# Software pipelining of the layernorm/split stage and of the FFN epilogue: vector work and stores moved to later trips or earlier in the same trip

A Trainium2 kernel in raw Bass, reviewed for correctness before it was run.

## The reference

~~~python
import numpy as np
import jax
import jax.numpy as jnp
def _softmax(x, axis=-1):
    return jax.nn.softmax(x, axis=axis)
def _gelu(x):
    return jax.nn.gelu(x, approximate=True)
def _silu(x):
    return jax.nn.silu(x)
def _sigmoid(x):
    return jax.nn.sigmoid(x)
def _layernorm(x, axis=-1, eps=1e-05):
    m = jnp.mean(x, axis=axis, keepdims=True)
    v = jnp.var(x, axis=axis, keepdims=True)
    return (x - m) / jnp.sqrt(v + eps)
def _scatter_add(tgt, idx, src, axis=0):
    return tgt.at[idx].add(src)
def _segment_sum(src, seg, n):
    return jax.ops.segment_sum(src, seg, n)
kernel_name = 'mk_xattn_ffn_d1_seqx_r2_380688'
def setup_inputs(seed: int=0):
    np.random.seed(seed)
    _w = jnp.asarray
    def _rec_inputs():
        import jax
        import jax.numpy as jnp
        _rk = jax.random.key(seed)
        x = 7.22e-05 + 1 * jax.random.normal(jax.random.fold_in(_rk, 1), (8, 512, 1024), jnp.float32)
        _lenS = 512 - jax.random.randint(jax.random.fold_in(_rk, 7), (8,), 0, max(1, 512 // 4) + 1, jnp.int32)
        _lenS2 = 512 - jax.random.randint(jax.random.fold_in(_rk, 8), (8,), 0, max(1, 512 // 4) + 1, jnp.int32)
        _ctx_512P = jax.random.normal(jax.random.fold_in(_rk, 11), (8, 16, 256), jnp.float32)
        _ctx_512c = jax.random.dirichlet(jax.random.fold_in(_rk, 511), 0.3 * jnp.ones((16,), jnp.float32), (8, 512))
        _ctx_512t = jnp.einsum('bsk,bkd->bsd', _ctx_512c, _ctx_512P)
        _ctx_512t = _ctx_512t * jax.lax.rsqrt(jnp.mean(jnp.square(_ctx_512t)) + 1e-12) * 0.953939
        ctx_512 = -0.000514642 + 1.00011 * (_ctx_512t + 0.3 * jax.random.normal(jax.random.fold_in(_rk, 611), (8, 512, 256), jnp.float32))
        return (x, ctx_512)
    x, ctx_512 = _rec_inputs()
    def _L0_xattn_setup():
        import jax, jax.numpy as jnp
        import numpy as np
        import math
        NUM_Q_HEADS = 32
        NUM_KV_HEADS = 8
        key = jax.random.key(seed)
        k1, k2, k3 = jax.random.split(key, 3)
        B, S, E = (2, 1024, 1024)
        kv_E = NUM_KV_HEADS * (E // NUM_Q_HEADS)
        q = jax.random.normal(k1, (B, S, E), dtype=jnp.float32)
        k = jax.random.normal(k2, (B, S, kv_E), dtype=jnp.float32)
        v = jax.random.normal(k3, (B, S, kv_E), dtype=jnp.float32)
        return {'q': q, 'k': k, 'v': v}
    _L0_xattn_all = _L0_xattn_setup()
    _L0_xattn_in = {k: v for k, v in _L0_xattn_all.items() if k in ()}
    del _L0_xattn_all
    def _L0_ffn_setup():
        import jax, jax.numpy as jnp
        import numpy as np
        B, T, D = (4, 512, 1024)
        N, S, H = (8, 8, 8)
        ETA = 1.0
        key = jax.random.key(seed)
        ks = jax.random.split(key, 9)
        return {'x': jax.random.normal(ks[0], (B, T, D), jnp.float32), 'select_weight': jax.random.normal(ks[1], (N, D, S), jnp.float32) / D, 'select_mean_diff': jax.random.normal(ks[2], (N, D), jnp.float32) / D, 'imp_center': jax.random.normal(ks[3], (N,), jnp.float32), 'imp_slope': jax.random.normal(ks[4], (N,), jnp.float32) * 5.0, 'lora_update': jax.random.normal(ks[5], (N, D, H), jnp.float32) * 0.02, 'lora_degen': jax.random.normal(ks[6], (N, D, H), jnp.float32) * 0.02, 'bias_w': jax.random.normal(ks[7], (N, D), jnp.float32) * 0.02, 'debias_w': jax.random.normal(ks[8], (N, D), jnp.float32) * 0.02}
    _L0_ffn_all = _L0_ffn_setup()
    _L0_ffn_in = {k: v for k, v in _L0_ffn_all.items() if k in ('select_weight', 'select_mean_diff', 'imp_center', 'imp_slope', 'lora_update', 'lora_degen', 'bias_w', 'debias_w')}
    del _L0_ffn_all
    return {'x': x, 'ctx_512': ctx_512, 'L0_ffn_select_weight': _L0_ffn_in['select_weight'], 'L0_ffn_select_mean_diff': _L0_ffn_in['select_mean_diff'], 'L0_ffn_imp_center': _L0_ffn_in['imp_center'], 'L0_ffn_imp_slope': _L0_ffn_in['imp_slope'], 'L0_ffn_lora_update': _L0_ffn_in['lora_update'], 'L0_ffn_lora_degen': _L0_ffn_in['lora_degen'], 'L0_ffn_bias_w': _L0_ffn_in['bias_w'], 'L0_ffn_debias_w': _L0_ffn_in['debias_w']}
def reference(x, ctx_512, L0_ffn_select_weight, L0_ffn_select_mean_diff, L0_ffn_imp_center, L0_ffn_imp_slope, L0_ffn_lora_update, L0_ffn_lora_degen, L0_ffn_bias_w, L0_ffn_debias_w):
    import jax
    import jax.numpy as jnp
    def _L0_xattn_ref(q, k, v):
        import jax, jax.numpy as jnp
        import numpy as np
        import math
        NUM_Q_HEADS = 32
        NUM_KV_HEADS = 8
        B, S, E = q.shape
        H, KV = (NUM_Q_HEADS, NUM_KV_HEADS)
        D = E // H
        G = H // KV
        scale = math.sqrt(D)
        qh = q.reshape(B, S, KV, G, D).transpose(0, 2, 3, 1, 4)
        kh = k.reshape(B, S, KV, D).transpose(0, 2, 1, 3)
        vh = v.reshape(B, S, KV, D).transpose(0, 2, 1, 3)
        scores = jnp.einsum('bkgsd,bktd->bkgst', qh, kh) / scale
        weights = jax.nn.softmax(scores, axis=-1)
        out = jnp.einsum('bkgst,bktd->bkgsd', weights, vh)
        return out.transpose(0, 3, 1, 2, 4).reshape(B, S, E)
    def _L0_ffn_ref(x, select_weight, select_mean_diff, imp_center, imp_slope, lora_update, lora_degen, bias_w, debias_w):
        import jax, jax.numpy as jnp
        import numpy as np
        B, T, D = (4, 512, 1024)
        N, S, H = (8, 8, 8)
        ETA = 1.0
        x_diff = x[:, None, :, :] - select_mean_diff[None, :, None, :]
        x_diff = x_diff / jnp.linalg.norm(x_diff, axis=3, keepdims=True)
        cont = jnp.einsum('nds,bntd->bnts', select_weight, x_diff) ** 2
        score = cont.sum(axis=-1)
        gate = jax.nn.sigmoid(imp_slope[None, :, None] * (score - imp_center[None, :, None]))
        sel_scale = gate.max(axis=1)[..., None]
        sel_idx = gate.argmax(axis=1)
        debias = jnp.take(debias_w, sel_idx, axis=0)
        bias = jnp.take(bias_w, sel_idx, axis=0)
        upd = jnp.take(lora_update, sel_idx, axis=0)
        dgn = jnp.take(lora_degen, sel_idx, axis=0)
        x_debias = x - debias
        mod_x = jnp.einsum('btdh,btd->bth', upd, x_debias)
        degen_up = jnp.einsum('btdh,bth->btd', dgn, mod_x)
        mod_x_bias = ETA * (bias + degen_up)
        return (1.0 - sel_scale) * x + sel_scale * mod_x_bias
    x = x + _L0_xattn_ref(_layernorm(x, axis=-1), ctx_512, ctx_512)
    x = x + _L0_ffn_ref(_layernorm(x, axis=-1), L0_ffn_select_weight, L0_ffn_select_mean_diff, L0_ffn_imp_center, L0_ffn_imp_slope, L0_ffn_lora_update, L0_ffn_lora_degen, L0_ffn_bias_w, L0_ffn_debias_w)
    return x
_drawn_inputs = setup_inputs
def setup_inputs(seed=0):
    import zlib
    import numpy as np
    out = dict(_drawn_inputs(seed))
    spreads = {}
    factors = {'L0_ffn_bias_w': 3.508, 'L0_ffn_debias_w': 64.0}
    for name, (base, spread) in spreads.items():
        noise = np.random.default_rng([zlib.crc32(name.encode()), seed]).standard_normal(out[name].shape)
        drawn = base * np.exp(spread * noise) if base else spread * noise
        out[name] = jnp.asarray(drawn.astype(out[name].dtype))
    for name, factor in factors.items():
        out[name] = (out[name] * factor).astype(out[name].dtype)
    return out
~~~

## The kernel before

This version passed the check below.

Parts that the change does not touch are left out, as marked.

~~~python
import concourse.bass as bass
from concourse import mybir
from contextlib import ExitStack
def xattn_ffn(nc: bass.Bass, x, ctx_in, sel_w, sel_mu, imp_center, imp_slope, lora_up, lora_dn,
              bias_w, debias_w, out):
    f32, f16 = mybir.dt.float32, mybir.dt.float16
    ALU = mybir.AluOpType
    ACT = mybir.ActivationFunctionType
    AX = mybir.AxisListType
    P = 128
    B, S, E = x.shape
    CE = ctx_in.shape[2]
    D = 32
    KV = CE // D
    G = E // D // KV
    ST = S // P
    CB = CE // P
    NX, _, NS = sel_w.shape
    EC = E // P
    UNITS = B * KV
    TILES = B * ST
    EPS = 1e-5
    UP = 16.0
    EXP_SCALE = 1.0 / (UP * UP * D ** 0.5)
    SHIFT_UNIT = 4096.0
    NP3 = 3 * D
    STACK = NP3 + 2
    NE = NX * NS
    WC = 2 * NE + NX
    assert G * D == P and S == 512 and NE + NX <= P
    q_scr = nc.dram_tensor("q_split", [B, 2, KV, P, S], f16, kind="Internal").ap()
    k_scr = nc.dram_tensor("k_split", [B, 2, CB, P, S], f16, kind="Internal").ap()
    m_scr = nc.dram_tensor("row_shift", [UNITS, 2, G, S], f16, kind="Internal").ap()
    y_scr = nc.dram_tensor("attended", [B, S, E], f32, kind="Internal").ap()
    def wait(eng, sem, count):
        if not isinstance(count, int) or count > 0:
            eng.wait_ge(sem, count)
    with ExitStack() as keep:
        sem = lambda name: keep.enter_context(nc.semaphore(name))
        ident = keep.enter_context(nc.sbuf_tensor("ident", [P, P], f32))
        ones = keep.enter_context(nc.sbuf_tensor("ones", [P, P], f32))
        power = keep.enter_context(nc.sbuf_tensor("power", [P, 1], f32))
        consts_set, ident_set = sem("consts_set"), sem("ident_set")
        with ExitStack() as own:
            sb = lambda name, shape, dt: own.enter_context(nc.sbuf_tensor(name, shape, dt))
            xin = sb("xin", [P, 2, E], f32)
            cin = sb("cin", [P, 2, CE], f32)
            xn = sb("xn", [P, 2, E], f32)
            stats = sb("stats", [P, 2, 2, 6], f32)
            mv = sb("mv", [P, 2, 2], f32)
            var_eps = sb("var_eps", [P, 2], f32)
            rstd = sb("rstd", [P, 2], f32)
            q_parts = sb("q_parts", [P, 2, 2, KV, 2 * P], f16)
            k_parts = sb("k_parts", [P, 2, 2, CB, 2 * P], f16)
            q_ps = own.enter_context(nc.psum_tensor("q_ps", [P, 2, KV, P], f32))
            k_ps = own.enter_context(nc.psum_tensor("k_ps", [P, 2, 4, P], f32))
            x_in = [sem("x_in0"), sem("x_in1")]
            split_out = [sem("split_out0"), sem("split_out1")]
            stats_done, mv_done, var_ready = sem("stats_done"), sem("mv_done"), sem("var_ready")
            rstd_done, xn_done = sem("rstd_done"), sem("xn_done")
            turned, high_done, low_done = sem("turned"), sem("high_done"), sem("low_done")
            block = own.enter_context(nc.Block())
            def batches(eng, body):
                body(0)
                with eng.Fori(1, B) as b:
                    body(b)
            @block.sync
            def _(sp):
                def load(b, t):
                    n = ST * b + t
                    wait(sp, xn_done, n - 1)
                    wait(sp, turned, n - 1)
                    sp.dma_start(xin[:, t % 2, :], x[bass.ds(b, 1), t * P:(t + 1) * P, :]
                                 .rearrange("o p e -> (o p) e")).then_inc(x_in[t % 2], 16)
                    sp.dma_start(cin[:, t % 2, :], ctx_in[bass.ds(b, 1), t * P:(t + 1) * P, :]
                                 .rearrange("o p e -> (o p) e")).then_inc(x_in[t % 2], 16)
                def store(b, pair):
                    n = ST * b + 2 * pair
                    wait(sp, low_done, 2 * n + 4)
                    cols = slice(2 * pair * P, (2 * pair + 2) * P)
                    sp.dma_start(q_scr[bass.ds(b, 1), :, :, :, cols].rearrange("o l h p s -> p (o l h) s"),
                                 q_parts[:, pair].rearrange("p l h s -> p (l h) s")
                                 ).then_inc(split_out[pair], 16)
                    sp.dma_start(k_scr[bass.ds(b, 1), :, :, :, cols].rearrange("o l h p s -> p (o l h) s"),
                                 k_parts[:, pair].rearrange("p l h s -> p (l h) s")
                                 ).then_inc(split_out[pair], 16)
                def body(b):
                    for t in range(ST):
                        load(b, t)
                        if t == 2:
                            store(b, 0)
                    store(b, 1)
                batches(sp, body)
                for pair in range(2):
                    sp.wait_ge(split_out[pair], 32 * B)
            @block.gpsimd
            def _(pool):
                pool.memset(ident[:], 0.0).then_inc(ident_set, 1)
                pool.memset(ones[:], 1.0).then_inc(consts_set, 1)
                pool.memset(power[:], -0.5).then_inc(consts_set, 1)
                pool.wait_ge(ident_set, 1)
                pool.affine_select(out=ident[:], in_=ident[:], compare_op=ALU.not_equal, fill=1.0,
                                   base=0, pattern=[[-1, P]], channel_multiplier=1
                                   ).then_inc(consts_set, 1)
                pool.wait_ge(consts_set, 3)
                def body(b):
                    for t in range(ST):
                        n, k = ST * b + t, t % 2
                        wait(pool, var_ready, n + 1)
                        wait(pool, xn_done, n - 1)
                        pool.tensor_tensor(rstd[:, k:k + 1], var_eps[:, k:k + 1], power[:], ALU.pow
                                           ).then_inc(rstd_done, 1)
                batches(pool, body)
            @block.vector
            def _(dve):
                def low(out, ps, high, n, which):
                    wait(dve, high_done, 2 * n + 1 + which)
                    dve.scalar_tensor_tensor(out=out, in0=ps, scalar=UP, in1=high, op0=ALU.mult,
                                             op1=ALU.subtract).then_inc(low_done, 1)
                def body(b):
                    for t in range(ST):
                        n, k, pair, half = ST * b + t, t % 2, t // 2, t % 2
                        dve.wait_ge(x_in[k], 32 * (2 * b + t // 2 + 1))
                        dve.bn_stats(stats[:, k, 0, :], xin[:, k, 0:512])
                        dve.bn_stats(stats[:, k, 1, :], xin[:, k, 512:1024]).then_inc(stats_done, 1)
                        dve.wait_ge(stats_done, n + 1)
                        dve.bn_aggr(mv[:, k, :], stats[:, k]).then_inc(mv_done, 1)
                        dve.wait_ge(mv_done, n + 1)
                        dve.tensor_scalar_add(var_eps[:, k:k + 1], mv[:, k, 1:2], EPS
                                              ).then_inc(var_ready, 1)
                        dve.wait_ge(rstd_done, n + 1)
                        wait(dve, turned, n - 1)
                        dve.tensor_scalar(xn[:, k, :], xin[:, k, :], mv[:, k, 0:1], rstd[:, k:k + 1],
                                          ALU.subtract, ALU.mult).then_inc(xn_done, 1)
                        cols = slice(half * P, (half + 1) * P)
                        low(q_parts[:, pair, 1, :, cols], q_ps[:, k], q_parts[:, pair, 0, :, cols], n, 0)
                        low(k_parts[:, pair, 1, :, cols], k_ps[:, k, 0:CB], k_parts[:, pair, 0, :, cols], n, 1)
                batches(dve, body)
            @block.tensor
            def _(pe):
                pe.wait_ge(consts_set, 3)
                def body(b):
                    for t in range(ST):
                        n, k = ST * b + t, t % 2
                        pe.wait_ge(xn_done, n + 1)
                        wait(pe, low_done, 2 * n - 2)
                        for h in range(KV):
                            pe.transpose(q_ps[:, k, h, :], xn[:, k, h * P:(h + 1) * P], ident[:])
                        for c in range(CB):
                            last = pe.transpose(k_ps[:, k, c, :], cin[:, k, c * P:(c + 1) * P], ident[:])
                        last.then_inc(turned, 1)
                batches(pe, body)
            @block.scalar
            def _(act):
                def body(b):
                    for t in range(ST):
                        n, k, pair, half = ST * b + t, t % 2, t // 2, t % 2
                        cols = slice(half * P, (half + 1) * P)
                        act.wait_ge(turned, n + 1)
                        if half == 0:
                            wait(act, split_out[pair], 32 * b)
                        act.activation(q_parts[:, pair, 0, :, cols], q_ps[:, k], ACT.Copy, scale=UP
                                       ).then_inc(high_done, 1)
                        act.activation(k_parts[:, pair, 0, :, cols], k_ps[:, k, 0:CB], ACT.Copy, scale=UP
                                       ).then_inc(high_done, 1)
                batches(act, body)
        with ExitStack() as own2:
            sb2 = lambda name, shape, dt: own2.enter_context(nc.sbuf_tensor(name, shape, dt))
            q_stack = sb2("q_stack", [STACK, 2, G, S], f16)
            k_stack = sb2("k_stack", [STACK, 2, S], f16)
            stacks_set = sem("stacks_set")
            def load_stack(sp, b, h, k, arrived):
                of_q = q_scr[bass.ds(b, 1), :, bass.ds(h, 1), :, :].rearrange(
                    "o l c (g d) s -> d (o c l) g s", d=D)
                for row, part in enumerate((0, 0, 1)):
                    sp.dma_start(q_stack[row * D:(row + 1) * D, k], of_q[:, part]).then_inc(arrived, 16)
                of_k = k_scr[bass.ds(b, 1), :, bass.ds(h // (P // D), 1), bass.ds(h % (P // D) * D, D), :]
                of_k = of_k.rearrange("o l c d s -> d (o c l) s")
                for row, part in enumerate((0, 1, 0)):
                    sp.dma_start(k_stack[row * D:(row + 1) * D, k], of_k[:, part]).then_inc(arrived, 16)
            def pairs(eng, body):
                for k in range(2):
                    body(k, k, 0, k)
                with eng.Fori(1, UNITS // 2) as j:
                    for k in range(2):
                        body(2 * j + k, k, j // (KV // 2), j % (KV // 2) * 2 + k)
            with ExitStack() as own:
                sb = lambda name, shape, dt: own.enter_context(nc.sbuf_tensor(name, shape, dt))
                row_max = sb("row_max", [P, 2, G * ST], f32)
                shift = sb("shift", [G * ST, 2, 2, P], f16)
                NCH = G * ST // 2
                s_ps = own.enter_context(nc.psum_tensor("s_ps", [P, 2, 2, S], f32))
                m_ps = own.enter_context(nc.psum_tensor("m_ps", [G * ST, 2, 512], f32))
                m_in = [sem("m_in0"), sem("m_in1")]
                m_out = [sem("m_out0"), sem("m_out1")]
                scored, reduced, max_turned = sem("scored"), sem("reduced"), sem("max_turned")
                shift_high, shift_low = sem("shift_high"), sem("shift_low")
                block = own.enter_context(nc.Block())
                @block.gpsimd
                def _(pool):
                    pool.memset(k_stack[NP3:STACK], SHIFT_UNIT).then_inc(stacks_set, 1)
                @block.sync
                def _(sp):
                    def store(u, k):
                        wait(sp, shift_low, u + 1)
                        sp.dma_start(m_scr[bass.ds(u, 1)].rearrange("o l g (t s) -> (g t) (o l) s", t=ST),
                                     shift[:, k]).then_inc(m_out[k], 16)
                    def body(u, k, b, h):
                        wait(sp, scored, NCH * (u - 1))
                        load_stack(sp, b, h, k, m_in[k])
                        if not isinstance(u, int) or u >= 2:
                            store(u - 2, k)
                    pairs(sp, body)
                    for k in range(2):
                        store(UNITS - 2 + k, k)
                    for k in range(2):
                        sp.wait_ge(m_out[k], 16 * (UNITS // 2))
                @block.tensor
                def _(pe):
                    def turn_max(u, k):
                        wait(pe, reduced, NCH * (u + 1))
                        wait(pe, shift_low, u - 1)
                        pe.transpose(m_ps[:, k, 0:P], row_max[:, k, :], ident[:]).then_inc(max_turned, 1)
                    def body(u, k, b, h):
                        wait(pe, m_in[k], 96 * ((u - k) // 2 + 1))
                        for c in range(NCH):
# ... lines 227 to 232 left out
                            last.then_inc(scored, 1)
                            if c == 1 and (not isinstance(u, int) or u >= 1):
                                turn_max(u - 1, 1 - k)
                    pairs(pe, body)
                    turn_max(UNITS - 1, 1)
                @block.vector
                def _(dve):
                    def low(u, k):
                        wait(dve, shift_high, u + 1)
                        dve.scalar_tensor_tensor(out=shift[:, k, 1, :], in0=m_ps[:, k, 0:P],
                                                 scalar=-1.0 / SHIFT_UNIT, in1=shift[:, k, 0, :],
                                                 op0=ALU.mult, op1=ALU.subtract).then_inc(shift_low, 1)
                    def body(u, k, b, h):
                        wait(dve, max_turned, u - 1)
                        for c in range(NCH):
                            wait(dve, scored, NCH * u + c + 1)
                            dve.reduce_max(row_max[:, k, 2 * c:2 * c + 2], s_ps[:, c % 2], AX.X
                                           ).then_inc(reduced, 1)
                            if c == 4 and (not isinstance(u, int) or u >= 1):
                                low(u - 1, 1 - k)
                    pairs(dve, body)
                    low(UNITS - 1, 1)
                @block.scalar
                def _(act):
# ... lines 257 to 262 left out
            with ExitStack() as own:
                sb = lambda name, shape, dt: own.enter_context(nc.sbuf_tensor(name, shape, dt))
# ... lines 265 to 276 left out
                NCH = ST * G // 2
                RING = 3
                s_ps = own.enter_context(nc.psum_tensor("st_ps", [P, RING, 2, S], f32))
                o_ps = own.enter_context(nc.psum_tensor("o_ps", [P, S], f32))
                dt_ps = own.enter_context(nc.psum_tensor("dt_ps", [P, S], f32))
# ... lines 282 to 291 left out
                CYCLE = 6
                def units(eng, body, start=0, lag=0):
# ... lines 294 to 299 left out
                    for u in range(UNITS // CYCLE * CYCLE, UNITS):
                        body(u, u % CYCLE, u // KV, u % KV)
                at_least = lambda u, least: not isinstance(u, int) or u >= least
                @block.sync
                def _(sp):
                    def store(u, k, b, h):
                        wait(sp, res_added, u + 1)
                        sp.dma_start(y_scr[bass.ds(b, 1), :, bass.ds(h * P, P)]
# ... lines 308 to 313 left out
                    def body(u, k, b, h):
# ... lines 315 to 324 left out
                        if at_least(u, 3):
                            store(u - 3, k + 3, (u - 3) // KV, (u - 3) % KV)
                    units(sp, body)
                    load_res(UNITS - 1, UNITS - 1, B - 1, KV - 1)
                    for u in range(UNITS - 3, UNITS):
                        store(u, u, u // KV, u % KV)
                    for s in range(2):
                        sp.wait_ge(a_out[s], 16 * (UNITS // 2))
                @block.tensor
                def _(pe):
# ... lines 335 to 371 left out
                    def body(u, k, b, h):
                        more = not isinstance(u, int) or u < UNITS - 1
                        if more:
                            arrived(u + 1, k + 1)
                        for t in range(ST):
                            if more:
                                score(u + 1, k + 1, 2 * t)
                                score(u + 1, k + 1, 2 * t + 1)
                            if t == 0 and at_least(u, 1):
                                denominators(u - 1)
                            if t == ST - 1 and at_least(u, 1):
                                turn_out(u - 1)
                            weigh(u, k, t)
# ... lines 385 to 466 left out
        with ExitStack() as own:
            sb = lambda name, shape, dt: own.enter_context(nc.sbuf_tensor(name, shape, dt))
            SLOTS = 3
# ... lines 470 to 481 left out
            rank = sb("rank", [P, NX], f32)
            xa = sb("xa", [P, SLOTS, E], f32)
            y = sb("y", [P, SLOTS, E], f32)
            yT = sb("yT", [P, EC, P], f32)
            xy = sb("xy", [P, E], f32)
            x_out = sb("x_out", [P, SLOTS, E], f32)
            mixT = sb("mixT", [P, P], f32)
            mix = sb("mix", [P, SLOTS, P], f32)
            stats = sb("stats3", [P, 2, 6], f32)
            mv = sb("mv3", [P, SLOTS, 2], f32)
            var_eps = sb("var_eps3", [P, 1], f32)
            rstd = sb("rstd3", [P, SLOTS], f32)
            y_sq = sb("y_sq", [P, SLOTS], f32)
            diff = sb("diff", [P, 2 * NE], f32)
            sq = sb("sq", [P, NE], f32)
            small = sb("small", [P, 12, NX], f32)
            z_e = sb("z_e", [P, NX], f32)
            keep_x = sb("keep_x", [P, SLOTS], f32)
            y_ps = own.enter_context(nc.psum_tensor("y_ps", [P, EC, P], f32))
            z_ps = own.enter_context(nc.psum_tensor("z_ps", [P, 512], f32))
            mix_ps = own.enter_context(nc.psum_tensor("mix_ps", [P, 512], f32))
            r_ps = own.enter_context(nc.psum_tensor("r_ps", [P, E], f32))
            w_in, zeroed, prep, folded = sem("w_in"), sem("zeroed"), sem("prep"), sem("folded")
            down_turned, down_copied, cst_done = sem("down_turned"), sem("down_copied"), sem("cst_done")
            t_in = [sem(f"t_in{i}") for i in range(SLOTS)]
            t_out = [sem(f"t_out{i}") for i in range(SLOTS)]
            ln_chain, gate_chain, xy_done = sem("ln_chain"), sem("gate_chain"), sem("xy_done")
            var_ready, rstd_done, y_done = sem("var_ready3"), sem("rstd_done3"), sem("y_done")
# ... lines 510 to 513 left out
            LAGS = 2
            def steps(eng, body):
                for i in range(SLOTS):
                    body(i, i)
                with eng.Fori(1, TILES // SLOTS) as j:
                    for k in range(SLOTS):
                        body(SLOTS * j + k, k)
                for i in range(TILES // SLOTS * SLOTS, TILES + LAGS):
                    body(i, i % SLOTS)
            live = lambda i: not isinstance(i, int) or 0 <= i < TILES
            x_tiles = y_scr.rearrange("b (t p) e -> (b t) p e", p=P)
            o_tiles = out.rearrange("b (t p) e -> (b t) p e", p=P)
            @block.sync
            def _(sp):
# ... lines 528 to 536 left out
                def body(i, k):
                    if live(i):
                        wait(sp, final, i - 2)
                        sp.dma_start(xa[:, k, :], x_tiles[bass.ds(i, 1)].rearrange("o p e -> (o p) e")
                                     ).then_inc(t_in[k], 16)
                    if live(i - 2):
                        wait(sp, final, i - 1)
                        sp.dma_start(o_tiles[bass.ds(i - 2, 1)].rearrange("o p e -> (o p) e"),
                                     x_out[:, (k + 1) % SLOTS, :]).then_inc(t_out[(k + 1) % SLOTS], 16)
                steps(sp, body)
                for k in range(SLOTS):
                    sp.wait_ge(t_out[k], 16 * len(range(k, TILES, SLOTS)))
            @block.gpsimd
            def _(pool):
# ... lines 551 to 555 left out
                def body(i, k):
                    if live(i):
                        wait(pool, var_ready, i + 1)
                        pool.tensor_tensor(rstd[:, k:k + 1], var_eps[:], power[:], ALU.pow
# ... lines 560 to 562 left out
            def _(pe):
                pe.wait_ge(prep, 1)
                for half in range(2):
                    if half:
                        pe.wait_ge(down_copied, 1)
                    for i in range(4):
                        last = pe.transpose(mix_ps[0:NE, i * P:(i + 1) * P],
                                            deg_cols[:, 4 * half + i, :], ident[:])
                    last.then_inc(down_turned, 1)
                pe.wait_ge(prep, 5)
                pe.matmul(z_ps[:, 0:WC + 2 * NX], ones[:], c_part[:], start=True, stop=True
                          ).then_inc(folded, 1)
                pe.wait_ge(cst_done, 2)
                def body(i, k):
                    if live(i - 1):
                        wait(pe, yT_done, i)
                        wait(pe, z_read, i - 1)
                        for c in range(EC):
                            last = pe.matmul(z_ps[:, 0:WC], yT[:, c, :], w_all[:, c, :],
                                             start=(c == 0), stop=(c == EC - 1))
                        last.then_inc(z_done, 1)
                    if live(i - 2):
                        wait(pe, mix_done, i - 1)
                        pe.transpose(mix_ps[:, 0:P], mix[:, (k + 1) % SLOTS, :], ident[:]
                                     ).then_inc(mix_turned, 1)
                        wait(pe, mixT_done, i - 1)
                        wait(pe, final, i - 2)
                        for half in range(2):
                            last = pe.matmul(r_ps[:, half * 512:(half + 1) * 512], mixT[:],
                                             down[:, half * 512:(half + 1) * 512], start=True, stop=True)
                        last.then_inc(r_done, 1)
                    if live(i):
                        wait(pe, y_done, i + 1)
                        wait(pe, yT_done, i)
                        for c in range(EC):
                            last = pe.transpose(y_ps[:, c, :], y[:, k, c:E:EC], ident[:])
                        last.then_inc(y_turned, 1)
                steps(pe, body)
            @block.scalar
            def _(act):
                act.wait_ge(zeroed, 2)
                for half in range(2):
                    act.wait_ge(down_turned, half + 1)
                    act.activation(down[0:NE, :].rearrange("m (p c) -> m c p", c=EC)[:, 4 * half:4 * half + 4, :],
                                   mix_ps[0:NE, :].rearrange("m (c p) -> m c p", c=4), ACT.Copy
                                   ).then_inc(down_copied, 1)
                act.wait_ge(folded, 1)
                act.activation(cst[:], z_ps[:, 0:WC + 2 * NX], ACT.Copy).then_inc(cst_done, 1)
                act.wait_ge(cst_done, 1)
                act.activation(neg_slope[:], cst[:, WC + NX:], ACT.Copy, scale=-1.0).then_inc(cst_done, 1)
                def body(i, k):
                    if live(i - 2):
                        wait(act, mix_turned, i - 1)
                        wait(act, r_done, i - 2)
                        act.activation(mixT[:], mix_ps[:, 0:P], ACT.Copy).then_inc(mixT_done, 1)
                    if live(i - 1):
                        wait(act, e_ready, i)
                        act.activation(z_e[:], small[:, 5, :], ACT.Exp).then_inc(e_done, 1)
                    if live(i):
                        wait(act, y_turned, i + 1)
                        wait(act, z_done, i)
                        act.activation(yT[:], y_ps[:], ACT.Copy).then_inc(yT_done, 1)
                steps(act, body)
            @block.vector
            def _(dve):
                dve.wait_ge(w_in, 128)
                dve.wait_ge(zeroed, 3 + NX)
                for n, w in enumerate((sel_sb, upd_sb)):
                    dve.tensor_copy(w_all[:, :, n * NE:(n + 1) * NE].rearrange("p c (n s) -> p c n s", n=NX),
                                    w[:].rearrange("p n c s -> p c n s"))
                dve.tensor_copy(deg_cols[:].rearrange("p c (n s) -> p c n s", n=NX),
                                deg_sb[:].rearrange("p n c s -> p c n s"))
                dve.tensor_copy(w_all[:, :, 2 * NE:], mu_sb[:].rearrange("p n c -> p c n")).then_inc(prep, 1)
                for n, (w, m) in enumerate(((sel_sb, mu_sb), (upd_sb, deb_sb))):
                    dve.tensor_tensor(prod[:, n], w[:].rearrange("p n c s -> p n s c"),
                                      m[:].unsqueeze(2).to_broadcast([P, NX, NS, EC]), ALU.mult)
                dve.tensor_tensor(prod[:, 2, :, 0, :], mu_sb[:], mu_sb[:], ALU.mult).then_inc(prep, 1)
                dve.wait_ge(prep, 2)
                for n in range(2):
                    dve.reduce_sum(c_part[:, n * NE:(n + 1) * NE],
                                   prod[:, n].rearrange("p n s c -> p (n s) c"), AX.X).then_inc(prep, 1)
                dve.reduce_sum(c_part[:, 2 * NE:WC], prod[:, 2, :, 0, :], AX.X).then_inc(prep, 1)
                dve.wait_ge(cst_done, 2)
                LN, GATE = 4, 15
                row = lambda j: small[:, j, :]
                def normalise(i, k):
                    wait(dve, t_in[k], 16 * ((i - k) // SLOTS + 1))
                    dve.bn_stats(stats[:, 0, :], xa[:, k, 0:512])
                    dve.bn_stats(stats[:, 1, :], xa[:, k, 512:1024]).then_inc(ln_chain, 1)
                    dve.wait_ge(ln_chain, LN * i + 1)
                    dve.bn_aggr(mv[:, k, :], stats[:]).then_inc(ln_chain, 1)
                    dve.wait_ge(ln_chain, LN * i + 2)
                    wait(dve, rstd_done, i)
                    dve.tensor_scalar_add(var_eps[:], mv[:, k, 1:2], EPS).then_inc(var_ready, 1)
                    dve.wait_ge(rstd_done, i + 1)
                    dve.tensor_scalar(y[:, k, :], xa[:, k, :], mv[:, k, 0:1], rstd[:, k:k + 1],
                                      ALU.subtract, ALU.mult).then_inc(y_done, 1)
                    dve.scalar_tensor_tensor(out=y_sq[:, k:k + 1], in0=rstd[:, k:k + 1],
                                             scalar=float(E), in1=rstd[:, k:k + 1], op0=ALU.mult,
                                             op1=ALU.mult).then_inc(ln_chain, 1)
                    dve.wait_ge(ln_chain, LN * i + 3)
                    dve.tensor_scalar(y_sq[:, k:k + 1], y_sq[:, k:k + 1], mv[:, k, 1:2], None,
                                      ALU.mult).then_inc(ln_chain, 1)
                def gate(i, k):
                    count = [0]
                    def link(ins):
                        count[0] += 1
                        ins.then_inc(gate_chain, 1)
                        dve.wait_ge(gate_chain, GATE * i + count[0])
                    wait(dve, z_done, i + 1)
                    link(dve.tensor_tensor(diff[:], z_ps[:, 0:2 * NE], cst[:, 0:2 * NE], ALU.subtract))
                    dve.scalar_tensor_tensor(out=row(0), in0=z_ps[:, 2 * NE:WC], scalar=-2.0,
                                             in1=cst[:, 2 * NE:WC], op0=ALU.mult, op1=ALU.add
                                             ).then_inc(z_read, 1)
                    link(dve.tensor_tensor(sq[:], diff[:, 0:NE], diff[:, 0:NE], ALU.mult))
                    dve.wait_ge(z_read, i + 1)
                    link(dve.tensor_scalar(row(1), row(0), y_sq[:, k:k + 1], None, ALU.add))
                    link(dve.reduce_sum(row(2), sq[:].rearrange("p (n s) -> p n s", n=NX), AX.X))
                    link(dve.reciprocal(row(3), row(1)))
                    link(dve.tensor_tensor(row(4), row(2), row(3), ALU.mult))
                    link(dve.tensor_tensor(row(6), row(4), cst[:, WC:WC + NX], ALU.subtract))
                    link(dve.tensor_tensor(row(7), row(6), neg_slope[:], ALU.mult))
                    wait(dve, e_done, i)
                    dve.tensor_scalar_min(row(5), row(7), 87.0).then_inc(e_ready, 1)
                    wait(dve, e_done, i + 1)
                    link(dve.tensor_scalar_add(row(8), z_e[:], 1.0))
                    link(dve.reciprocal(row(9), row(8)))
                    link(dve.reduce_max(row(10)[:, 0:1], row(9), AX.X))
                    link(dve.scalar_tensor_tensor(out=row(11), in0=row(9), scalar=row(10)[:, 0:1],
                                                  in1=rank[:], op0=ALU.is_ge, op1=ALU.mult))
                    link(dve.reduce_max(row(10)[:, 1:2], row(11), AX.X))
                    wait(dve, mix_turned, i - 2)
                    link(dve.tensor_scalar(mix[:, k, NE:NE + NX], row(11), row(10)[:, 1:2],
                                           row(10)[:, 0:1], ALU.is_equal, ALU.mult))
                    link(dve.tensor_scalar(keep_x[:, k:k + 1], row(10)[:, 0:1], -1.0, 1.0,
                                           ALU.mult, ALU.add))
                    dve.tensor_tensor(mix[:, k, 0:NE].rearrange("p (n s) -> p n s", n=NX),
                                      diff[:, NE:].rearrange("p (n s) -> p n s", n=NX),
                                      mix[:, k, NE:NE + NX].unsqueeze(2).to_broadcast([P, NX, NS]),
                                      ALU.mult).then_inc(mix_done, 1)
                    assert count[0] == GATE, count
                def finish(i, k):
                    wait(dve, final, i)
                    dve.scalar_tensor_tensor(out=xy[:], in0=y[:, k, :], scalar=keep_x[:, k:k + 1],
                                             in1=xa[:, k, :], op0=ALU.mult, op1=ALU.add
                                             ).then_inc(xy_done, 1)
                    wait(dve, xy_done, i + 1)
                    wait(dve, r_done, i + 1)
                    wait(dve, t_out[k], 16 * ((i - k) // SLOTS))
                    dve.tensor_tensor(x_out[:, k, :], xy[:], r_ps[:], ALU.add).then_inc(final, 1)
                def body(i, k):
                    if live(i):
                        normalise(i, k)
                    if live(i - 1):
                        gate(i - 1, (k + 2) % SLOTS)
                    if live(i - 2):
                        finish(i - 2, (k + 1) % SLOTS)
                steps(dve, body)
_INS = ['x', 'ctx_512', 'L0_ffn_select_weight', 'L0_ffn_select_mean_diff', 'L0_ffn_imp_center',
        'L0_ffn_imp_slope', 'L0_ffn_lora_update', 'L0_ffn_lora_degen', 'L0_ffn_bias_w',
        'L0_ffn_debias_w']
def kernel(**inputs):
    import numpy as _np
    import concourse.bacc as _bacc
    from concourse import mybir as _mybir
    from concourse.bass_utils import run_bass_kernel_spmd as _run
    nc = _bacc.Bacc("TRN2", target_bir_lowering=False, num_devices=1)
    arrays, args = {}, []
    for name in _INS:
        a = _np.ascontiguousarray(inputs[name])
        arrays[f"in_{name}_dram"] = a
        args.append(nc.dram_tensor(f"in_{name}_dram", a.shape, _mybir.dt.from_np(a.dtype), kind="ExternalInput").ap())
    args.append(nc.dram_tensor("out_0_dram", inputs['x'].shape, _mybir.dt.float32, kind="ExternalOutput").ap())
    xattn_ffn(nc, *args)
    r = _run(nc, [arrays], core_ids=[0])
    return r.results[0]["out_0_dram"]
~~~

## The change

In the first stage the vector engine no longer waits for a tile's transposes and high halves right after normalising it. The low-half split of tile n-1 now fills the gaps in tile n's statistics chain, and the sync engine's stores move behind later loads to match. In the FFN stage the skip-connection product of tile i-2 moves out of `finish` into `normalise(i)`, where it fills the gap between `bn_stats` and `bn_aggr`; the drain trips still issue it just before `finish`.

~~~diff
--- before.py
+++ after.py
@@ -86,12 +86,14 @@
                                  ).then_inc(split_out[pair], 16)
                 def body(b):
                     for t in range(ST):
                         load(b, t)
-                        if t == 2:
+                        if t == 1 and (not isinstance(b, int) or b > 0):
+                            store(b - 1, 1)
+                        if t == 3:
                             store(b, 0)
-                    store(b, 1)
                 batches(sp, body)
+                store(B - 1, 1)
                 for pair in range(2):
                     sp.wait_ge(split_out[pair], 32 * B)
             @block.gpsimd
             def _(pool):
@@ -116,27 +118,37 @@
                 def low(out, ps, high, n, which):
                     wait(dve, high_done, 2 * n + 1 + which)
                     dve.scalar_tensor_tensor(out=out, in0=ps, scalar=UP, in1=high, op0=ALU.mult,
                                              op1=ALU.subtract).then_inc(low_done, 1)
+                def low_q(n, t):
+                    k, pair, cols = t % 2, t // 2 % 2, slice(t % 2 * P, (t % 2 + 1) * P)
+                    low(q_parts[:, pair, 1, :, cols], q_ps[:, k], q_parts[:, pair, 0, :, cols], n, 0)
+                def low_k(n, t):
+                    k, pair, cols = t % 2, t // 2 % 2, slice(t % 2 * P, (t % 2 + 1) * P)
+                    low(k_parts[:, pair, 1, :, cols], k_ps[:, k, 0:CB], k_parts[:, pair, 0, :, cols], n, 1)
                 def body(b):
                     for t in range(ST):
-                        n, k, pair, half = ST * b + t, t % 2, t // 2, t % 2
+                        n, k = ST * b + t, t % 2
+                        before = not isinstance(n, int) or n > 0
                         dve.wait_ge(x_in[k], 32 * (2 * b + t // 2 + 1))
                         dve.bn_stats(stats[:, k, 0, :], xin[:, k, 0:512])
                         dve.bn_stats(stats[:, k, 1, :], xin[:, k, 512:1024]).then_inc(stats_done, 1)
                         dve.wait_ge(stats_done, n + 1)
+                        if before:
+                            low_q(n - 1, t + 3)
                         dve.bn_aggr(mv[:, k, :], stats[:, k]).then_inc(mv_done, 1)
                         dve.wait_ge(mv_done, n + 1)
                         dve.tensor_scalar_add(var_eps[:, k:k + 1], mv[:, k, 1:2], EPS
                                               ).then_inc(var_ready, 1)
+                        if before:
+                            low_k(n - 1, t + 3)
                         dve.wait_ge(rstd_done, n + 1)
                         wait(dve, turned, n - 1)
                         dve.tensor_scalar(xn[:, k, :], xin[:, k, :], mv[:, k, 0:1], rstd[:, k:k + 1],
                                           ALU.subtract, ALU.mult).then_inc(xn_done, 1)
-                        cols = slice(half * P, (half + 1) * P)
-                        low(q_parts[:, pair, 1, :, cols], q_ps[:, k], q_parts[:, pair, 0, :, cols], n, 0)
-                        low(k_parts[:, pair, 1, :, cols], k_ps[:, k, 0:CB], k_parts[:, pair, 0, :, cols], n, 1)
                 batches(dve, body)
+                low_q(TILES - 1, ST - 1)
+                low_k(TILES - 1, ST - 1)
             @block.tensor
             def _(pe):
                 pe.wait_ge(consts_set, 3)
                 def body(b):
@@ -649,8 +661,10 @@
                     wait(dve, t_in[k], 16 * ((i - k) // SLOTS + 1))
                     dve.bn_stats(stats[:, 0, :], xa[:, k, 0:512])
                     dve.bn_stats(stats[:, 1, :], xa[:, k, 512:1024]).then_inc(ln_chain, 1)
                     dve.wait_ge(ln_chain, LN * i + 1)
+                    if live(i - 2):
+                        skip_part(i - 2, (k + 1) % SLOTS)
                     dve.bn_aggr(mv[:, k, :], stats[:]).then_inc(ln_chain, 1)
                     dve.wait_ge(ln_chain, LN * i + 2)
                     wait(dve, rstd_done, i)
                     dve.tensor_scalar_add(var_eps[:], mv[:, k, 1:2], EPS).then_inc(var_ready, 1)
@@ -700,13 +714,14 @@
                                       diff[:, NE:].rearrange("p (n s) -> p n s", n=NX),
                                       mix[:, k, NE:NE + NX].unsqueeze(2).to_broadcast([P, NX, NS]),
                                       ALU.mult).then_inc(mix_done, 1)
                     assert count[0] == GATE, count
-                def finish(i, k):
+                def skip_part(i, k):
                     wait(dve, final, i)
                     dve.scalar_tensor_tensor(out=xy[:], in0=y[:, k, :], scalar=keep_x[:, k:k + 1],
                                              in1=xa[:, k, :], op0=ALU.mult, op1=ALU.add
                                              ).then_inc(xy_done, 1)
+                def finish(i, k):
                     wait(dve, xy_done, i + 1)
                     wait(dve, r_done, i + 1)
                     wait(dve, t_out[k], 16 * ((i - k) // SLOTS))
                     dve.tensor_tensor(x_out[:, k, :], xy[:], r_ps[:], ALU.add).then_inc(final, 1)
@@ -715,8 +730,10 @@
                         normalise(i, k)
                     if live(i - 1):
                         gate(i - 1, (k + 2) % SLOTS)
                     if live(i - 2):
+                        if not live(i):
+                            skip_part(i - 2, (k + 1) % SLOTS)
                         finish(i - 2, (k + 1) % SLOTS)
                 steps(dve, body)
 _INS = ['x', 'ctx_512', 'L0_ffn_select_weight', 'L0_ffn_select_mean_diff', 'L0_ffn_imp_center',
         'L0_ffn_imp_slope', 'L0_ffn_lora_update', 'L0_ffn_lora_degen', 'L0_ffn_bias_w',
~~~

## The check

The check is the build for the chip, then a run in the instruction-level simulator with its race detector on. The run must end, and the outputs must be finite and agree with the reference within bounds. The ways it can end:

A. it passes
B. a data race: two accesses to the same memory (SBUF, PSUM or DRAM) that nothing orders, a PSUM bank conflict among them
C. a semaphore race: a wait that different increments can meet, or an increment or clear that is not ordered with a wait and can change what the wait sees
D. deadlock or hang: instructions wait on each other for ever, whether the build finds the cycle, the simulator stops, or the run times out
E. NaN or inf turns up in an output or on the way
F. wrong values: finite, but they differ from the reference by more than the check allows
G. a read of memory that was never written or still holds another tile's data, or an access out of bounds
H. the build refuses the kernel: no space, an operand or instruction that the hardware rules do not allow, or a check of the builder such as low-precision accumulation
I. the chip stops the program with an error

## The review, before the run

**Slot indices of the delayed split.** `low_q(n - 1, t + 3)` derives `k`, `pair` and `cols` from t+3.
- t=0 gives 3: k=1, pair 1, second half, which is the last tile of the previous batch.
- t=1 gives 4: k=0, pair 0, first half.
- t=2 gives 5: k=1, pair 0, second half.
- t=3 gives 6: k=0, pair 1, first half.

All four are right. The tail calls with (31, 3) are right too. `before` skips only n=0, so 1 + 31 trips produce 31 splits in the loop and one after it. `low_done` ends at 64.

**q_ps / k_ps reuse.** PE waits `wait(pe, low_done, 2 * n - 2)` before it overwrites slot n%2. That means the splits through tile n-2 are done, and they are issued in DVE trip n-1. Each split waited for `high_done`, so ACT's reads are covered as well. Each k slot of `q_ps` is 4 KiB and of `k_ps` 2 KiB, so PE on slot n%2 and DVE on the other slot use different banks. ACT and DVE stay ordered per bank by `2 * n + 1 + which`.

**q_parts / k_parts reuse.** ACT waits `split_out[pair] >= 32 * b` at the first half of a pair. DVE's low write follows ACT's high write through `high_done`. The store waits for `2 * n + 4`, so both tiles of the pair are complete in both parts. Only one store per `split_out` semaphore is in flight, because the next one needs splits that lie behind ACT's wait.

**Deadlock in stage one (least trusted place).** The SP order is now load(b,0), load(b,1), store(b-1,1), load(b,2), load(b,3), store(b,0).
- store(b-1,1) needs `low_done >= 8b`, reached in DVE trip 4b, which needs only load(b,0).
- store(b,0) needs `8b+4`, reached in trip 4b+2, which needs load(b,2). Moving this store from t==2 to t==3 still leaves load(b,2) ahead of it.
- ACT at tile 4b+2 needs store(b-1,1). That depends only on splits through 4b-1, so no cycle arises.
- DVE trip 4b+3 waits for ACT's tile 4b+2, and everything that tile needs was issued before load(b,3).
- The last store runs after the loop and needs 64, which the two tail splits supply.

**Store counts.** Pair 0 is stored for b=0..7. Pair 1 is stored for b-1=0..6 plus `store(B - 1, 1)`. Both reach 32·8, which the final waits expect. `ds(b - 1, 1)` starts at 0 in the loop, in bounds.

**Other stage-one buffers.** `xin` and `cin` reloads still wait for `xn_done` and `turned` of n-1. `xn` waits for `turned`. `stats`, `mv`, `var_eps` and `rstd` keep their waits, and the inserted splits touch none of them.

**FFN skip product.** `skip_part(i - 2, (k + 1) % SLOTS)` uses slot (i-2)%3, correct.
- `keep_x` was written by gate(i-2) in trip i-1, and its `link` waits for completion.
- `y` of that tile is ordered through PE, ACT and `z_done`.
- `xy` reuse is covered by `wait(dve, final, i)`, which means finish(i-3) is complete in the previous trip.
- `xa` in that slot is reloaded by SP for tile i+1 only after `final >= i-1`, which follows finish(i-2).
- `y` is rewritten in slot i%3, a different slot.

**FFN trip counts.** Trips 0 and 1 have no skip. Trip 2 does tile 0, and trips 3..31 do tiles 1..29 inside `normalise`. Trips 32 and 33 are not live, so `if not live(i)` issues tiles 30 and 31. Each tile gets exactly one `xy_done`. `LN` and `GATE` counts are unchanged, since `skip_part` increments neither chain.

**Build and numerics.** `skip_part` is defined before `steps` runs. No allocation grows. Symbolic subtraction such as `u - 2` in a `bass.ds` already builds elsewhere. The arithmetic and operands are the same, so values should not move.

Chances: A 93%, B 2%, C 1%, D 2%, E 0.3%, F 0.7%, G 0.3%, H 0.6%, I 0.1%.

Forecast: A

## The result

The version failed with a data race.

~~~text
RaceCondition: Single-core race (core 0)
WRITE(diff) without proper synchronization with prior op READ(diff) which is DVE instruction #2099, but this WRITE is only synchronized with DVE instructions through #2098.
Prior Instruction I-4953 : DVE TensorTensor wait:S[gate_chain]>=465 out=[dt.float32@mix_set:[[384, 128], [1, 64]]] in=[dt.float32@diff_set+64:[[128, 128], [1, 64]], dt.float32@mix_set+64:[[384, 128], [1, 8], [0, 8]]] op=AluOpType.mult  update:S[mix_done]++1
Current Instruction I-4959 : DVE TensorTensor wait:S[z_done]>=32 out=[dt.float32@diff_set:[[128, 128], [1, 128]]] in=[dt.float32@z_ps_set:[[512, 128], [1, 128]], dt.float32@cst_set:[[152, 128], [1, 128]]] op=AluOpType.subtract  update:S[gate_chain]++1
~~~

## The repair

A later version passed the same check. Against the failing version:

~~~diff
--- before.py
+++ after.py
@@ -677,18 +677,19 @@
                     dve.wait_ge(ln_chain, LN * i + 3)
                     dve.tensor_scalar(y_sq[:, k:k + 1], y_sq[:, k:k + 1], mv[:, k, 1:2], None,
                                       ALU.mult).then_inc(ln_chain, 1)
                 def gate(i, k):
                     count = [0]
                     def link(ins):
                         count[0] += 1
                         ins.then_inc(gate_chain, 1)
                         dve.wait_ge(gate_chain, GATE * i + count[0])
+                    wait(dve, mix_done, i)
                     wait(dve, z_done, i + 1)
                     link(dve.tensor_tensor(diff[:], z_ps[:, 0:2 * NE], cst[:, 0:2 * NE], ALU.subtract))
                     dve.scalar_tensor_tensor(out=row(0), in0=z_ps[:, 2 * NE:WC], scalar=-2.0,
                                              in1=cst[:, 2 * NE:WC], op0=ALU.mult, op1=ALU.add
                                              ).then_inc(z_read, 1)
                     link(dve.tensor_tensor(sq[:], diff[:, 0:NE], diff[:, 0:NE], ALU.mult))
                     dve.wait_ge(z_read, i + 1)
                     link(dve.tensor_scalar(row(1), row(0), y_sq[:, k:k + 1], None, ALU.add))
                     link(dve.reduce_sum(row(2), sq[:].rearrange("p (n s) -> p n s", n=NX), AX.X))
~~~

## Why

The last instruction of `gate`, the product that ends in `.then_inc(mix_done, 1)`, reads `diff[:, NE:]`. It is the one reader of `diff` that is not passed through `link`, so DVE does not wait for it inside `gate`. The next tile's gate begins by overwriting all of `diff` after only `wait(dve, z_done, i + 1)`. Nothing in `gate` orders the two, so the order has to come from waits that stand between two calls of `gate`.

The message says that a wait on a DVE instruction covers DVE instructions up to that one ("synchronized with DVE instructions through #2098"). Any wait by DVE on a DVE compute instruction issued after the product therefore covers the read.

Before the change there was such a wait after every gate from trip 2 on. `finish` issued the `xy` product and then ran `wait(dve, xy_done, i + 1)`, and `finish(i - 2)` follows `gate(i - 1)` in each trip. In trips with a live tile, `normalise` gave a second cover: `dve.wait_ge(ln_chain, LN * i + 1)` waits on a `bn_stats` issued after the previous gate.

The change moved the `xy` product into `normalise`, ahead of `gate` in the same trip. The wait in `finish` stayed, but now it is on an instruction older than the gate's product, so it no longer covers that product. In steady trips the `ln_chain` wait still does. In the first trip without a live tile it is missing.

The numbers place it. `TILES` is 32, `GATE` is 15. The prior instruction waits for `gate_chain` >= 465 = 15·30 + 15, so it is the product of `gate(30)`, in trip 31. The current instruction waits for `z_done` >= 32, so it is the first write of `gate(31)`, in trip 32.

Trip 31 runs `normalise(31)` with `skip_part(29)` inside, then `gate(30)`, then `finish(29)`. Trip 32 has no `normalise` and starts with `gate(31)`. `skip_part(30)`, issued under `if not live(i)`, comes only after `gate(31)`.

The remaining waits between the two do not help:
- `xy_done` >= 30 is met by `skip_part(29)`, before `gate(30)`.
- `r_done` >= 30 rests on PE's wait for `mix_done` >= 30, tile 29's product; tile 30's is the 31st.
- `t_out[2]` >= 144 rests on the store of tile 26.
- `z_done` >= 32 rests on `z_read` >= 31 and, through ACT's `yT_done`, on `e_ready` >= 31, both raised in `gate(30)` ahead of the product. In trip 32 PE issues those matmuls before its wait for `mix_done` >= 31.

What is left is the wait on 465, met by the `keep_x` instruction just ahead of the product. That fits #2098 and #2099, although the listing of numbers is not shown. Trip 33 calls no `gate`, so this hole occurs once.

The repair adds `wait(dve, mix_done, i)` at the head of `gate`. For `gate(31)` it asks for 31, and the 31st increment is attached to the `gate(30)` product itself. It is a real completion wait on the reader, in front of the write, so it cures the fault and does not merely silence the checker. It cannot deadlock, since that product is earlier in DVE's own queue. In live trips from 2 on it repeats an order that `ln_chain` already gave.

The shown difference holds nothing else. The delayed splits and moved stores of the first stage and the new place of `skip_part` stand unchanged in the version that passed.

## On a chip

Harm on a chip is not shown: the measured hazard on the Trainium skill page "VectorE: DVE Perf Modes" is a read after a write on one engine, which one intervening DVE op removes, while this is a write after a read with the `x_out` add of `finish(29)` queued between. That page gives no measurement for this direction, and no chip run is shown, so whether only the checker objects is open.

## The review in hindsight

The step that stopped too early is "Each tile gets exactly one `xy_done`. `LN` and `GATE` counts are unchanged, since `skip_part` increments neither chain." The counts are right, but the review went no further than the counts, and equal counts do not mean equal order. It checked the operands of the moved instruction (`keep_x`, `y`, `xy`, `xa`) and never asked what else the old pair of `xy` product and `wait(dve, xy_done, i + 1)` had been ordering. `diff` does not appear in the review.

The printed code was enough. In `gate` every instruction is linked or waited for (the `e_ready` one through `e_done`) except the one with `.then_inc(mix_done, 1)`, and it reads `diff`, a single buffer that the next `gate` overwrites first. Asking which wait covers it, trip by trip, finds `ln_chain` in live trips and nothing in trip 32. The review had that trip in hand, "Trips 32 and 33 are not live", but used it only to count skips. It named the first stage's deadlock as the least trusted place, and its finding there, that no cycle arises, held in the version that passed.

## What to carry to other kernels

When an instruction and its increment move earlier, a wait left behind on that semaphore covers less, even though every count stays the same. List the instructions between the old place and the new one, and find for each what now orders it against the next use of its buffers. Do this separately for the drain trips of a software pipeline, where the stage that supplied the order by accident may be absent. In raw code, a last instruction whose completion its own engine never awaits is the first suspect.
